# A change to a kernel

A Trainium2 kernel in raw Bass. Each change is traced through the code before it is run; then its result is given, and at the end why.

## The inputs

The reference program's inputs, by name, type and shape:

~~~text
x: float32 [1250, 128]
src: int32 [20000]
dst: int32 [20000]
edge_attr_50: float32 [20000, 50]
edge_weight: float32 [20000]
L0_gnn_f_w0: float32 [50, 128]
L0_gnn_f_b0: float32 [128]
L0_gnn_f_w1: float32 [128, 128]
L0_gnn_f_b1: float32 [128]
L0_gnn_f_w2: float32 [128, 128]
L0_gnn_f_b2: float32 [128]
L0_gnn_f_w3: float32 [128, 128]
L0_gnn_f_b3: float32 [128]
L0_gnn_lin1_w: float32 [128, 128]
L0_gnn_lin2_w: float32 [128, 128]
L0_gnn_lin2_b: float32 [128]
L0_gnn_lin_w: float32 [128, 128]
L0_gnn_lin_b: float32 [128]
~~~

## The kernel

This version passes the check below. Parts that the changes do not touch are left out, as marked.

~~~python
from contextlib import ExitStack
import concourse.bass as bass
from concourse import mybir
NODES, EDGES, FEAT, EDGE_FEAT = 1250, 20000, 128, 50
CUTOFF = 10.0
PI = 3.141592653589793
LN_EPS = 1e-5
TILE = 125
TILES = EDGES // TILE
TILES_PER_GROUP = 4
GROUP = TILE * TILES_PER_GROUP
GROUPS = EDGES // GROUP
PAIRS = GROUPS // 2
PAIR_TILES = 2 * TILES_PER_GROUP
ROWS = 128
NODE_CHUNKS = -(-NODES // ROWS)
NODES_PAD = NODE_CHUNKS * ROWS
FULL_CHUNKS = NODES // ROWS
REST = NODES - FULL_CHUNKS * ROWS
WINDOW = 64
MAX_PASSES = -(-NODES // WINDOW)
AGG_COLS = NODES + WINDOW
ODD_BASE = 64
RAW_GROUPS = 2
GATHER_SLOTS = 4
TURNS = PAIRS // 2
def gnn_layer(nc, lin1_xT, x_nodes, srcT, edge_tables, dst_groups, edge_attrT, w_mlp, w_node, biases, row_b3, row_lin_b, out):
    fp32 = mybir.dt.float32
    int32 = mybir.dt.int32
    ALU = mybir.AluOpType
    ACT = mybir.ActivationFunctionType
    AX_X = mybir.AxisListType.X
    GELU = ACT.Gelu_apprx_tanh
    with ExitStack() as ctx:
        def sb(name, shape, dt=fp32):
            return ctx.enter_context(nc.sbuf_tensor(name, shape, dt))
        def sem(name):
            return ctx.enter_context(nc.semaphore(name))
# ... lines 39 to 43 left out
        row_lin_b_sb = sb("row_lin_b_sb", [1, 4 * FEAT])
        xf_sb = sb("xf_sb", [ROWS, NODE_CHUNKS, FEAT])
        xf_dram = nc.dram_tensor("xf_dram", [NODES, FEAT], fp32, kind="Internal").ap()
# ... lines 47 to 60 left out
        ident = sb("ident", [ROWS, ROWS])
        ones = sb("ones", [GROUPS, ROWS])
# ... lines 63 to 65 left out
        max_span = sb("max_span", [1, 1])
# ... lines 67 to 73 left out
        gathered = sb("gathered", [ROWS, GATHER_SLOTS, TILES_PER_GROUP, FEAT])
        raw_x = sb("raw_x", [ROWS, RAW_GROUPS, TILES_PER_GROUP, FEAT])
        raw_xT = sb("raw_xT", [FEAT, RAW_GROUPS, TILES_PER_GROUP * ROWS])
# ... lines 77 to 79 left out
        pre4 = sb("pre4", [TILE, 2, TILES_PER_GROUP, FEAT])
        h4 = sb("h4", [TILE, 2, TILES_PER_GROUP, FEAT])
        messages = sb("messages", [TILE, 4, TILES_PER_GROUP, FEAT])
# ... lines 83 to 85 left out
        nodeT = sb("nodeT", [FEAT, NODES_PAD])
# ... lines 87 to 93 left out
        def bank(name):
            return ctx.enter_context(nc.psum_tensor(name, [128, 512], fp32))
        ps1 = [bank("ps1_even"), bank("ps1_odd")]
        ps23 = [bank("ps23_even"), bank("ps23_odd")]
        ps4 = [bank("ps4_even"), bank("ps4_odd")]
        ps_agg = [bank("ps_agg_even"), bank("ps_agg_odd")]
        chunk_cuts = ((0, 4), (4, 8), (8, NODE_CHUNKS))
        xf_bank = (ps4[0], ps4[1], ps_agg[1])
        pieces = ((0, 2), (2, 6), (6, NODE_CHUNKS))
        node_bank = (ps1[0], ps1[1], ps23[0])
        out_bank = (ps23[1], ps4[0], ps4[1])
# ... lines 105 to 108 left out
        xT_sb = lin1_xT_sb[:, FEAT:FEAT + NODES_PAD]
# ... lines 110 to 115 left out
        src_loaded = sem("src_loaded")
# ... lines 117 to 122 left out
        raw_copied = sem("raw_copied")
        raw_product = sem("raw_product")
        xf_product = sem("xf_product")
        xf_copied = sem("xf_copied")
        xf_stored = sem("xf_stored")
        out_stored = sem("out_stored")
        consts_ready = sem("consts_ready")
# ... lines 130 to 142 left out
        act4_done = sem("act4_done")
        bias4_done = sem("bias4_done")
        hit_done = sem("hit_done")
        message_done = sem("message_done")
        group_begun = sem("group_begun")
        scatter_done = sem("scatter_done")
        agg_added = sem("agg_added")
        gather_landed = [sem(f"gather_landed_{s}") for s in range(GATHER_SLOTS)]
# ... lines 151 to 158 left out
        message_credit = GATHER_SLOTS
        agg_credit = 2
# ... lines 161 to 164 left out
            def load_edges(pair, slot):
                for b in range(2):
                    sp.dma_start(edge_in[b * ODD_BASE:b * ODD_BASE + EDGE_FEAT, slot, :],
                                 edge_attrT[bass.ds(pair, 1), b, :, :].rearrange("o f e -> (o f) e"))\
                        .then_inc(edge_loaded[slot], 16)
# ... lines 170 to 202 left out
        def _(pool):
            nc.gpsimd.iota(iota_i[:, :], pattern=[[1, MAX_PASSES * WINDOW]], base=0, channel_multiplier=0)\
                .then_inc(consts_ready, 1)
            nc.gpsimd.memset(ones[:, :], 1.0).then_inc(consts_ready, 1)
            nc.gpsimd.memset(ident[:, :], 0.0).then_inc(consts_ready, 1)
            pool.wait_ge(consts_ready, 3)
            nc.gpsimd.affine_select(out=ident[:, :], in_=ident[:, :], compare_op=ALU.not_equal, fill=1.0,
                                    base=0, pattern=[[-1, ROWS]], channel_multiplier=1).then_inc(consts_ready, 1)
            pool.wait_ge(src_loaded, 16)
            for g in range(RAW_GROUPS):
                for t in range(TILES_PER_GROUP):
# ... lines 214 to 221 left out
            with pool.Fori(0, passes) as r:
                for g in range(RAW_GROUPS, GROUPS):
                    b = g % GATHER_SLOTS
                    pool.wait_ge(message_done, r * GROUPS + g + 1)
                    pool.sem_inc(group_begun, 1)
                    for t in range(TILES_PER_GROUP):
# ... lines 228 to 233 left out
        def _(act):
# ... lines 235 to 241 left out
            for k, (c0, c1) in enumerate(chunk_cuts):
                act.wait_ge(xf_product, k + 1)
                nc.scalar.activation(xf_sb[:, c0:c1, :], xf_bank[k][:, 0:(c1 - c0) * FEAT]
                                     .rearrange("p (c f) -> p c f", f=FEAT), ACT.Copy).then_inc(xf_copied, 1)
            act.dma_start(w_node_sb[:, :, :], w_node).then_inc(late_loaded, 16)
            act.dma_start(row_lin_b_sb[:, :], row_lin_b).then_inc(late_loaded, 16)
            def gelu(out_ap, in_ap, layer, done):
                if layer is None:
                    nc.scalar.activation(out_ap, in_ap, GELU).then_inc(done, 1)
                else:
                    nc.scalar.activation(out_ap, in_ap, GELU, bias=biases_sb[:, layer:layer + 1]).then_inc(done, 1)
            act.wait_ge(w_loaded, 48)
            def gelu1(before, p, b):
                act.wait_ge(l1_done, before * 4 + (2 * p + b + 1))
                gelu(h1[:, b, :], ps1[b][:, 0:GROUP], 0, act1_done)
            def gelu2(before, p, b):
                act.wait_ge(l2_done, before * 4 + (2 * p + b + 1))
                gelu(h2[:, b, :], ps23[b][:, 0:GROUP], 1, act2_done)
            def gelu3(before, p, b):
                act.wait_ge(l3_done, before * 4 + (2 * p + b + 1))
                gelu(h3[:, b, :], ps23[b][:, 0:GROUP], 2, act3_done)
            def gelu4(before, p, b):
                act.wait_ge(bias4_done, before * 4 + (2 * p + b + bias4_credit + 1))
                gelu(h4[:, b, :, :], pre4[:, b, :, :], None, act4_done)
            def copy_raw(r, g):
                act.wait_ge(raw_turned, r * RAW_GROUPS + g + 1)
                nc.scalar.activation(raw_xT[:, g, :], ps_agg[g][:, :], ACT.Copy).then_inc(raw_copied, 1)
            for b in range(2):
                act.wait_ge(l1_done, b + 1)
                gelu(h1[:, b, :], ps1[b][:, 0:GROUP], 0, act1_done)
            act.wait_ge(passes_ready, 1)
            passes = act.value_load(passes_i[0:1, 0:1], min_val=1, max_val=MAX_PASSES)
            with act.Fori(0, passes) as r:
# ... lines 275 to 281 left out
                copy_raw(r, 0)
                copy_raw(r, 1)
                gelu4(first, 0, 0)
                gelu2(first, 1, 0)
                gelu2(first, 1, 1)
                gelu4(first, 0, 1)
                gelu1(first, 2, 0)
                gelu1(first, 2, 1)
                gelu3(first, 1, 0)
                gelu3(first, 1, 1)
                with act.Fori(0, TURNS - 1) as j:
                    before = r * TURNS + j
                    for p in (2, 3):
                        gelu4(before, p - 1, 0)
                        gelu2(before, p, 0)
                        gelu2(before, p, 1)
                        gelu4(before, p - 1, 1)
                        gelu1(before, p + 1, 0)
                        gelu1(before, p + 1, 1)
                        gelu3(before, p, 0)
                        gelu3(before, p, 1)
                last = r * TURNS + (TURNS - 1)
                gelu4(last, 1, 0)
                gelu4(last, 1, 1)
            def node_gelu(k):
                n0, n1 = pieces[k][0] * ROWS, pieces[k][1] * ROWS
                act.wait_ge(node2_done, k + 1)
                gelu(nodeT[:, n0:n1], node_bank[k][:, 0:n1 - n0], 3, node_gelu_done)
            def root(k):
                c0, c1 = pieces[k]
                act.wait_ge(var_done, k + 1)
                nc.scalar.activation(std[:, c0:c1].rearrange("p (c o) -> p c o", o=1), mean_var[:, c0:c1, 1:2],
                                     ACT.Sqrt, bias=eps[:, 0:1]).then_inc(std_done, 1)
# ... lines 315 to 329 left out
        def _(pe):
# ... lines 331 to 340 left out
            pe.wait_ge(consts_ready, 4)
            pe.wait_ge(diag_ready, 2)
            nc.tensor.matmul(ps_agg[0][:, 0:2 * GROUPS], ones[0:GROUPS, :],
                             diag[:, :, :].rearrange("p a g -> p (a g)"), start=True, stop=True).then_inc(rows_ready, 1)
            pe.wait_ge(w_loaded, 48)
            def layer1(loads, slot):
                pe.wait_ge(edge_loaded[slot], loads)
                for b in range(2):
                    rows = slice(b * ODD_BASE, b * ODD_BASE + EDGE_FEAT)
                    nc.tensor.matmul(ps1[b][:, 0:GROUP], w0[b], edge_in[rows, slot, :],
                                     start=True, stop=True).then_inc(l1_done, 1)
# ... lines 352 to 354 left out
            with pe.Fori(0, passes) as r:
                def layer2(before, p, b):
                    pe.wait_ge(act1_done, before * 4 + (2 * p + b + 1))
                    nc.tensor.matmul(ps23[b][:, 0:GROUP], w_mlp_sb[:, 1, :], h1[:, b, :],
                                     start=True, stop=True).then_inc(l2_done, 1)
                def layer3(before, p, b):
                    pe.wait_ge(act2_done, before * 4 + (2 * p + b + 1))
                    nc.tensor.matmul(ps23[b][:, 0:GROUP], w_mlp_sb[:, 2, :], h2[:, b, :],
                                     start=True, stop=True).then_inc(l3_done, 1)
                def layer4(before, p, b):
                    g = before * 4 + (2 * p + b)
                    pe.wait_ge(act3_done, g + 1)
                    pe.wait_ge(bias4_done, g + (bias4_credit - 1))
                    for t in range(TILES_PER_GROUP):
                        last = nc.tensor.matmul(ps4[b][0:TILE, t * FEAT:(t + 1) * FEAT],
                                                h3[:, b, t * TILE:(t + 1) * TILE], w_mlp_sb[:, 3, :],
                                                start=True, stop=True)
                    last.then_inc(l4_done, 1)
                def next_layer1(before, p):
                    layer1(before * 32 + 32 * ((p + 1) // 2 + 1), (p + 1) % 2)
                def scatter(before, p, b):
                    g, slot = before * 4 + (2 * p + b), (2 * p + b) % 4
                    pe.wait_ge(message_done, g + (message_credit + 1))
                    pe.wait_ge(agg_added, g + (agg_credit - 1))
                    for t in range(TILES_PER_GROUP):
                        last = nc.tensor.matmul(ps_agg[b][:, 0:WINDOW], messages[:, slot, t, :],
                                                onehot[:, p % 2, b * TILES_PER_GROUP + t, :],
                                                start=(t == 0), stop=(t == TILES_PER_GROUP - 1))
                    last.then_inc(scatter_done, 1)
                def turn_raw(g):
                    pe.wait_ge(raw_landed[g], 16 * TILES_PER_GROUP)
                    pe.wait_ge(agg_added, r * GROUPS + agg_credit)
                    for t in range(TILES_PER_GROUP):
                        last = nc.tensor.matmul(ps_agg[g][:, t * ROWS:(t + 1) * ROWS], raw_x[:, g, t, :], ident[:, :],
                                                start=True, stop=True)
                    last.then_inc(raw_turned, 1)
                def lin1_raw(g):
                    pe.wait_ge(raw_copied, r * RAW_GROUPS + g + 1)
                    for t in range(TILES_PER_GROUP):
                        last = nc.tensor.matmul(ps_agg[g][:, t * FEAT:(t + 1) * FEAT],
                                                raw_xT[:, g, t * ROWS:(t + 1) * ROWS], lin1_sb, start=True, stop=True)
                    last.then_inc(raw_product, 1)
                first = r * TURNS
# ... lines 398 to 402 left out
                turn_raw(0)
                turn_raw(1)
                layer4(first, 0, 0)
                layer2(first, 1, 0)
                layer4(first, 0, 1)
                layer2(first, 1, 1)
                next_layer1(first, 1)
                lin1_raw(0)
                lin1_raw(1)
                layer3(first, 1, 0)
                scatter(first, 0, 0)
                layer3(first, 1, 1)
                scatter(first, 0, 1)
                with pe.Fori(0, TURNS - 1) as j:
                    before = r * TURNS + j
                    for p in (2, 3):
                        layer4(before, p - 1, 0)
                        layer2(before, p, 0)
                        layer4(before, p - 1, 1)
                        layer2(before, p, 1)
                        next_layer1(before, p)
                        layer3(before, p, 0)
                        scatter(before, p - 1, 0)
                        layer3(before, p, 1)
                        scatter(before, p - 1, 1)
                last = r * TURNS + (TURNS - 1)
                layer4(last, 1, 0)
                layer4(last, 1, 1)
                pe.wait_ge(late_loaded, 32)
                pe.wait_ge(bias4_done, r * GROUPS + (GROUPS + bias4_credit))
                for k, (c0, c1) in enumerate(pieces):
                    nc.tensor.matmul(out_bank[k][:, 0:(c1 - c0) * FEAT], ones[0:1, :],
                                     row_lin_b_sb[:, 0:(c1 - c0) * FEAT], start=True, stop=False)
                    for c in range(c0, c1):
                        nc.tensor.matmul(out_bank[k][:, (c - c0) * FEAT:(c - c0 + 1) * FEAT],
                                         xT_sb[:, c * ROWS:(c + 1) * ROWS], ident[:, :], start=False, stop=False)
                for b in range(2):
                    scatter(last, 1, b)
            pe.wait_ge(agg_added, passes * GROUPS + agg_credit)
            pe.wait_ge(act1_done, passes * GROUPS + 2)
            def lin2(k):
                n0, n1 = pieces[k][0] * ROWS, pieces[k][1] * ROWS
                nc.tensor.matmul(node_bank[k][:, 0:n1 - n0], w_node_sb[:, 0, :], aggT[:, n0:n1],
                                 start=True, stop=True).then_inc(node2_done, 1)
            def lin(k):
                c0, c1 = pieces[k]
                pe.wait_ge(node_gelu_done, k + 1)
                for c in range(c0, c1):
                    last = nc.tensor.matmul(out_bank[k][:, (c - c0) * FEAT:(c - c0 + 1) * FEAT],
                                            nodeT[:, c * ROWS:(c + 1) * ROWS], w_node_sb[:, 1, :],
                                            start=False, stop=(c == c1 - 1))
                last.then_inc(node3_done, 1)
# ... lines 455 to 459 left out
        def _(dve):
            steps = [0]
            def chain(ins):
                steps[0] += 1
                ins.then_inc(setup_step, 1)
                dve.wait_ge(setup_step, steps[0])
# ... lines 466 to 476 left out
            dve.wait_ge(consts_ready, 4)
            nc.vector.tensor_scalar(diag[:, 0, :], ident[0:GROUPS, 0:GROUPS], lo_hi[:, 0:1], None, ALU.mult).then_inc(diag_ready, 1)
            nc.vector.tensor_scalar(diag[:, 1, :], ident[0:GROUPS, 0:GROUPS], span[:, 0:1], None, ALU.mult).then_inc(diag_ready, 1)
            dist = tables[0:TILE, 1, :].bitcast(fp32)
            dve.wait_ge(tables_loaded, 16)
# ... lines 482 to 485 left out
            chain(nc.vector.tensor_scalar(inside[:, :], dist, 0.0, 0.5, ALU.is_ge, ALU.mult))
            dve.wait_ge(rows_ready, 1)
            starts = iota_f[0:1, :].rearrange("p (w n) -> p w n", n=WINDOW)[:, :, 0:1]
            chain(nc.vector.tensor_reduce(max_span[:, :], ps_agg[0][0:1, GROUPS:2 * GROUPS], axis=AX_X, op=ALU.max))
# ... lines 490 to 493 left out
            chain(nc.vector.tensor_tensor(
                base_raw[:, :, :], starts.to_broadcast((1, MAX_PASSES, GROUPS)),
                ps_agg[0][0:1, 0:GROUPS].rearrange("p (o g) -> p o g", o=1).to_broadcast((1, MAX_PASSES, GROUPS)),
# ... lines 497 to 499 left out
            chain(nc.vector.tensor_tensor(
                dst_rel[:, :].rearrange("p (g t) -> p g t", t=TILES_PER_GROUP),
                dst_f[:, :].rearrange("p (g t) -> p g t", t=TILES_PER_GROUP),
                ps_agg[0][0:TILE, 0:GROUPS].rearrange("p (g o) -> p g o", o=1)
                .to_broadcast((TILE, GROUPS, TILES_PER_GROUP)), ALU.subtract))
            nc.vector.tensor_tensor(inside[:, :], inside[:, :], not_above[:, :], ALU.mult).then_inc(agg_added, agg_credit)
            dve.wait_ge(cosine_ready, 1)
            chain(nc.vector.tensor_scalar(half_cos[:, :], cosine[:, :], 1.0, None, ALU.add))
            chain(nc.vector.tensor_tensor(cut[:, :], half_cos[:, :], inside[:, :], ALU.mult))
            dve.wait_ge(passes_ready, 1)
            passes = dve.value_load(passes_i[0:1, 0:1], min_val=1, max_val=MAX_PASSES)
            dve.wait_ge(w_loaded, 48)
            with dve.Fori(0, passes) as r:
                nodes = iota_f[0:TILE, bass.ds(r * WINDOW, WINDOW)].rearrange("p (o n) -> p o n", o=1)\
                    .to_broadcast((TILE, PAIR_TILES, WINDOW))
                def add_bias4(before, p, b):
                    dve.wait_ge(l4_done, before * 4 + (2 * p + b + 1))
                    nc.vector.tensor_tensor(
                        pre4[:, b, :, :], ps4[b][0:TILE, :].rearrange("p (t f) -> p t f", f=FEAT),
                        row_b3_sb[:, :].rearrange("p (o f) -> p o f", o=1).to_broadcast((TILE, TILES_PER_GROUP, FEAT)),
                        ALU.add).then_inc(bias4_done, 1)
                def weigh_onehot(before, turn, p):
                    tiles = bass.ds(turn * (2 * PAIR_TILES) + p * PAIR_TILES, PAIR_TILES)
                    dst = dst_rel[:, tiles].rearrange("p (t o) -> p t o", o=1).to_broadcast((TILE, PAIR_TILES, WINDOW))
                    factor = cut[:, tiles].rearrange("p (t o) -> p t o", o=1).to_broadcast((TILE, PAIR_TILES, WINDOW))
                    nc.vector.tensor_tensor(hit[:, :, :], dst, nodes, ALU.is_equal).then_inc(hit_done, 1)
                    dve.wait_ge(hit_done, before * 2 + (p + 1))
                    nc.vector.tensor_tensor(onehot[:, p % 2, :, :], hit[:, :, :], factor, ALU.mult)
                def message(before, p, b, rows_of_x):
                    dve.wait_ge(act4_done, before * 4 + (2 * p + b + 1))
                    nc.vector.tensor_tensor(messages[:, (2 * p + b) % 4, :, :], h4[:, b, :, :], rows_of_x, ALU.mult)\
                        .then_inc(message_done, 1)
                def message_raw(g):
                    dve.wait_ge(raw_product, r * RAW_GROUPS + g + 1)
                    message(first, 0, g, ps_agg[g][0:TILE, :].rearrange("p (t f) -> p t f", f=FEAT))
                def message_xf(before, p, b, landed):
                    slot = (2 * p + b) % 4
                    dve.wait_ge(gather_landed[slot], landed)
                    message(before, p, b, gathered[0:TILE, slot, :, :])
                def add_windows(before, p):
                    cols = [dve.value_load(base_col[0:1, bass.ds(before * 4 + (2 * p + b), 1)], min_val=0, max_val=NODES)
                            for b in range(2)]
                    for b in range(2):
                        dve.wait_ge(scatter_done, before * 4 + (2 * p + b + 1))
                        dve.wait_ge(agg_added, before * 4 + (agg_credit + 2 * p + b))
                        window = aggT[:, bass.ds(cols[b], WINDOW)]
                        nc.vector.tensor_tensor(window, window, ps_agg[b][:, 0:WINDOW], ALU.add).then_inc(agg_added, 1)
                first = r * TURNS
                weigh_onehot(first, 0, 0)
                add_bias4(first, 0, 0)
                add_bias4(first, 0, 1)
                for g in range(RAW_GROUPS):
                    message_raw(g)
                add_windows(first, 0)
                with dve.Fori(0, TURNS - 1) as j:
                    before = r * TURNS + j
                    for p in (1, 2):
                        add_bias4(before, p, 0)
                        weigh_onehot(before, j, p)
                        add_bias4(before, p, 1)
                        for b in range(2):
                            message_xf(before, p, b, r * (64 * TURNS) + j * 64 + 64 if p == 1
                                       else r * (64 * (TURNS - 1)) + j * 64 + 64)
                        add_windows(before, p)
                last = r * TURNS + (TURNS - 1)
                add_bias4(last, 1, 0)
                weigh_onehot(last, TURNS - 1, 1)
                add_bias4(last, 1, 1)
                for b in range(2):
                    message_xf(last, 1, b, r * (64 * TURNS) + 64 * TURNS)
                add_windows(last, 1)
            ln = [0]
            def ln_chain(ins):
                ln[0] += 1
                ins.then_inc(ln_step, 1)
                dve.wait_ge(ln_step, ln[0])
            def variance(k):
                c0, c1 = pieces[k]
                dve.wait_ge(node3_done, k + 1)
                for c in range(c0, c1):
                    last = nc.vector.bn_stats(stats[:, c, :], out_bank[k][:, (c - c0) * FEAT:(c - c0 + 1) * FEAT])
                ln_chain(last)
                for c in range(c0, c1):
                    last = nc.vector.bn_aggr(mean_var[:, c, :], stats[:, c, :])
                last.then_inc(var_done, 1)
            def invert(k):
                c0, c1 = pieces[k]
                dve.wait_ge(std_done, k + 1)
                ln_chain(nc.vector.reciprocal(rstd[:, c0:c1], std[:, c0:c1]))
            def normalise(k):
                c0, c1 = pieces[k]
                for c in range(c0, c1):
                    last = nc.vector.tensor_scalar(normed[:, c, :], out_bank[k][:, (c - c0) * FEAT:(c - c0 + 1) * FEAT],
                                                   mean_var[:, c, 0:1], rstd[:, c:c + 1], ALU.subtract, ALU.mult)
                last.then_inc(normed_done[k], 1)
# ... lines 595 to 606 left out
_INS = ["lin1_xT", "x_nodes", "srcT", "edge_tables", "dst_groups", "edge_attrT", "w_mlp", "w_node", "biases",
        "row_b3", "row_lin_b"]
def kernel(**inputs):
    import numpy as np
    import concourse.bacc as bacc
    from concourse.bass_utils import run_bass_kernel_spmd
    get = {name: np.asarray(a) for name, a in inputs.items()}
    w = {name[len("L0_gnn_"):]: a for name, a in get.items() if name.startswith("L0_gnn_")}
    def per_edge(a):
        return np.pad(a.reshape(TILES, TILE).T, ((0, ROWS - TILE), (0, 0)))
    w0 = np.zeros((FEAT, FEAT), np.float32)
    w0[0:EDGE_FEAT] = w["f_w0"]
    w0[ODD_BASE:ODD_BASE + EDGE_FEAT] = w["f_w0"]
    data = {
        "lin1_xT": np.concatenate([w["lin1_w"], get["x"].T], axis=1), "x_nodes": get["x"],
        "srcT": per_edge(get["src"]),
        "edge_tables": np.stack([per_edge(get["dst"]), per_edge(get["edge_weight"]).view(np.int32)], axis=1),
        "dst_groups": get["dst"].reshape(GROUPS, GROUP),
        "edge_attrT": get["edge_attr_50"].reshape(PAIRS, 2, GROUP, EDGE_FEAT).transpose(0, 1, 3, 2),
        "w_mlp": np.stack([w0, w["f_w1"], w["f_w2"], w["f_w3"]], axis=1),
        "w_node": np.stack([w["lin2_w"], w["lin_w"]], axis=1),
        "biases": np.stack([w["f_b0"], w["f_b1"], w["f_b2"], w["lin2_b"]], axis=1),
        "row_b3": w["f_b3"].reshape(1, FEAT),
        "row_lin_b": np.tile(w["lin_b"], 4).reshape(1, 4 * FEAT),
    }
    nc = bacc.Bacc("TRN2", target_bir_lowering=False, num_devices=1)
    arrays, args = {}, []
    for name in _INS:
        a = np.ascontiguousarray(data[name])
        arrays[f"in_{name}"] = a
        args.append(nc.dram_tensor(f"in_{name}", a.shape, mybir.dt.from_np(a.dtype), kind="ExternalInput").ap())
    args.append(nc.dram_tensor("out_0", (NODES, FEAT), mybir.dt.float32, kind="ExternalOutput").ap())
    gnn_layer(nc, *args)
    result = run_bass_kernel_spmd(nc, [arrays], core_ids=[0])
    return result.results[0]["out_0"]
~~~

## The check

Each version is built for the chip and then run in the instruction-level simulator with its race detector on. The run must end, and the outputs must be finite and agree with the reference within bounds. A version can fail by a data race, a semaphore race, a deadlock, NaN or inf, wrong values, a read of memory that it has not written, or a refusal by the build. The simulator fills memory that was never written with NaN and refuses most reads of bytes that still belong to an earlier tile.

## Change 1, to the kernel above

~~~diff
--- before.py
+++ after.py
@@ -24,9 +24,15 @@
 RAW_GROUPS = 2
 GATHER_SLOTS = 4
 TURNS = PAIRS // 2
-def gnn_layer(nc, lin1_xT, x_nodes, srcT, edge_tables, dst_groups, edge_attrT, w_mlp, w_node, biases, row_b3, row_lin_b, out):
+PICK_TILE = TILES_PER_GROUP - 1
+PICKS = PAIRS - 1
+LAST_TURN = TURNS - 2
+def gathers_of(g):
+    return TILES_PER_GROUP - g % 2
+def gnn_layer(nc, lin1_xT, x_nodes, srcT, edge_tables, picked_src, dst_groups, edge_attrT, w_mlp, w_node, biases, row_b3, row_lin_b, out):
     fp32 = mybir.dt.float32
     int32 = mybir.dt.int32
+    bf16 = mybir.dt.bfloat16
     ALU = mybir.AluOpType
     ACT = mybir.ActivationFunctionType
     AX_X = mybir.AxisListType.X
@@ -77,12 +83,19 @@
         h1 = sb("h1", [FEAT, 2, GROUP])
         h2 = sb("h2", [FEAT, 2, GROUP])
         h3 = sb("h3", [FEAT, 2, GROUP])
-        pre4 = sb("pre4", [TILE, 2, TILES_PER_GROUP, FEAT])
-        h4 = sb("h4", [TILE, 2, TILES_PER_GROUP, FEAT])
+        pre4 = sb("pre4", [TILE, 4, TILES_PER_GROUP, FEAT])
+        h4 = sb("h4", [TILE, 4, TILES_PER_GROUP, FEAT])
         messages = sb("messages", [TILE, 4, TILES_PER_GROUP, FEAT])
         hit = sb("hit", [TILE, PAIR_TILES, WINDOW])
         onehot = sb("onehot", [TILE, 2, PAIR_TILES, WINDOW])
         aggT = sb("aggT", [FEAT, AGG_COLS])
+        picked_i = sb("picked_i", [ROWS, PICKS, TILE], int32)
+        picked_f = sb("picked_f", [ROWS, PICKS, TILE])
+        node_ids_i = sb("node_ids_i", [ROWS, NODE_CHUNKS], int32)
+        node_ids = sb("node_ids", [ROWS, NODE_CHUNKS])
+        xf_parts = sb("xf_parts", [ROWS, NODE_CHUNKS, 3, FEAT], bf16)
+        xf_rest = sb("xf_rest", [ROWS, NODE_CHUNKS, FEAT])
+        pick = sb("pick", [ROWS, NODE_CHUNKS, TILE], bf16)
         nodeT = sb("nodeT", [FEAT, NODES_PAD])
         stats = sb("stats", [ROWS, NODE_CHUNKS, 6])
         mean_var = sb("mean_var", [ROWS, NODE_CHUNKS, 2])
@@ -96,9 +109,11 @@
         ps1 = [bank("ps1_even"), bank("ps1_odd")]
         ps23 = [bank("ps23_even"), bank("ps23_odd")]
         ps4 = [bank("ps4_even"), bank("ps4_odd")]
-        ps_agg = [bank("ps_agg_even"), bank("ps_agg_odd")]
+        ps_agg = bank("ps_agg")
+        ps_pick = bank("ps_pick")
+        ps_raw = (ps_agg, ps_pick)
         chunk_cuts = ((0, 4), (4, 8), (8, NODE_CHUNKS))
-        xf_bank = (ps4[0], ps4[1], ps_agg[1])
+        xf_bank = (ps4[0], ps4[1], ps_pick)
         pieces = ((0, 2), (2, 6), (6, NODE_CHUNKS))
         node_bank = (ps1[0], ps1[1], ps23[0])
         out_bank = (ps23[1], ps4[0], ps4[1])
@@ -113,6 +128,11 @@
         pad_zeroed = sem("pad_zeroed")
         groups_loaded = sem("groups_loaded")
         tables_loaded = sem("tables_loaded")
+        picked_loaded = sem("picked_loaded")
+        parts_ready = sem("parts_ready")
+        pick_ready = sem("pick_ready")
+        pick_done = sem("pick_done")
+        pick_summed = sem("pick_summed")
         src_loaded = sem("src_loaded")
         w_loaded = sem("w_loaded")
         late_loaded = sem("late_loaded")
@@ -205,7 +225,9 @@
                 .then_inc(consts_ready, 1)
             nc.gpsimd.memset(ones[:, :], 1.0).then_inc(consts_ready, 1)
             nc.gpsimd.memset(ident[:, :], 0.0).then_inc(consts_ready, 1)
-            pool.wait_ge(consts_ready, 3)
+            nc.gpsimd.iota(node_ids_i[:, :], pattern=[[ROWS, NODE_CHUNKS]], base=0, channel_multiplier=1)\
+                .then_inc(consts_ready, 1)
+            pool.wait_ge(consts_ready, 4)
             nc.gpsimd.affine_select(out=ident[:, :], in_=ident[:, :], compare_op=ALU.not_equal, fill=1.0,
                                     base=0, pattern=[[-1, ROWS]], channel_multiplier=1).then_inc(consts_ready, 1)
             pool.wait_ge(src_loaded, 16)
@@ -224,7 +246,7 @@
                     b = g % GATHER_SLOTS
                     pool.wait_ge(message_done, r * GROUPS + g + 1)
                     pool.sem_inc(group_begun, 1)
-                    for t in range(TILES_PER_GROUP):
+                    for t in range(gathers_of(g)):
                         tile = g * TILES_PER_GROUP + t
                         nc.gpsimd.indirect_dma_start(
                             out=gathered[0:TILE, b, t, :], out_offset=None, in_=xf_dram[:, :],
@@ -245,6 +267,8 @@
                                      .rearrange("p (c f) -> p c f", f=FEAT), ACT.Copy).then_inc(xf_copied, 1)
             act.dma_start(w_node_sb[:, :, :], w_node).then_inc(late_loaded, 16)
             act.dma_start(row_lin_b_sb[:, :], row_lin_b).then_inc(late_loaded, 16)
+            act.dma_start(picked_i[:, :, :].rearrange("p k e -> p (k e)"), picked_src.to_broadcast((ROWS, PICKS * TILE)))\
+                .then_inc(picked_loaded, 16)
             def gelu(out_ap, in_ap, layer, done):
                 if layer is None:
                     nc.scalar.activation(out_ap, in_ap, GELU).then_inc(done, 1)
@@ -262,10 +286,11 @@
                 gelu(h3[:, b, :], ps23[b][:, 0:GROUP], 2, act3_done)
             def gelu4(before, p, b):
                 act.wait_ge(bias4_done, before * 4 + (2 * p + b + bias4_credit + 1))
-                gelu(h4[:, b, :, :], pre4[:, b, :, :], None, act4_done)
+                slot = (2 * p + b) % 4
+                gelu(h4[:, slot, :, :], pre4[:, slot, :, :], None, act4_done)
             def copy_raw(r, g):
                 act.wait_ge(raw_turned, r * RAW_GROUPS + g + 1)
-                nc.scalar.activation(raw_xT[:, g, :], ps_agg[g][:, :], ACT.Copy).then_inc(raw_copied, 1)
+                nc.scalar.activation(raw_xT[:, g, :], ps_raw[g][:, :], ACT.Copy).then_inc(raw_copied, 1)
             for b in range(2):
                 act.wait_ge(l1_done, b + 1)
                 gelu(h1[:, b, :], ps1[b][:, 0:GROUP], 0, act1_done)
@@ -279,30 +304,26 @@
                 gelu1(first, 1, 1)
                 gelu3(first, 0, 0)
                 gelu3(first, 0, 1)
-                copy_raw(r, 0)
-                copy_raw(r, 1)
-                gelu4(first, 0, 0)
-                gelu2(first, 1, 0)
-                gelu2(first, 1, 1)
-                gelu4(first, 0, 1)
-                gelu1(first, 2, 0)
-                gelu1(first, 2, 1)
-                gelu3(first, 1, 0)
-                gelu3(first, 1, 1)
-                with act.Fori(0, TURNS - 1) as j:
-                    before = r * TURNS + j
-                    for p in (2, 3):
-                        gelu4(before, p - 1, 0)
-                        gelu2(before, p, 0)
-                        gelu2(before, p, 1)
-                        gelu4(before, p - 1, 1)
-                        gelu1(before, p + 1, 0)
-                        gelu1(before, p + 1, 1)
-                        gelu3(before, p, 0)
-                        gelu3(before, p, 1)
-                last = r * TURNS + (TURNS - 1)
-                gelu4(last, 1, 0)
-                gelu4(last, 1, 1)
+                def pair(before, p):
+                    gelu4(before, p - 1, 0)
+                    gelu2(before, p, 0)
+                    gelu2(before, p, 1)
+                    gelu4(before, p - 1, 1)
+                    gelu1(before, p + 1, 0)
+                    gelu1(before, p + 1, 1)
+                    if p == 1:
+                        copy_raw(r, 0)
+                        copy_raw(r, 1)
+                    gelu3(before, p, 0)
+                    gelu3(before, p, 1)
+                for p in (1, 2, 3):
+                    pair(first, p)
+                with act.Fori(0, LAST_TURN) as j:
+                    pair(r * TURNS + j, 4)
+                    pair(r * TURNS + j, 5)
+                last = r * TURNS + LAST_TURN
+                gelu4(last, 3, 0)
+                gelu4(last, 3, 1)
             def node_gelu(k):
                 n0, n1 = pieces[k][0] * ROWS, pieces[k][1] * ROWS
                 act.wait_ge(node2_done, k + 1)
@@ -338,9 +359,9 @@
                     last = nc.tensor.matmul(xf_bank[k][:, (c - c0) * FEAT:(c - c0 + 1) * FEAT],
                                             xT_sb[:, c * ROWS:(c + 1) * ROWS], lin1_sb, start=True, stop=True)
                 last.then_inc(xf_product, 1)
-            pe.wait_ge(consts_ready, 4)
+            pe.wait_ge(consts_ready, 5)
             pe.wait_ge(diag_ready, 2)
-            nc.tensor.matmul(ps_agg[0][:, 0:2 * GROUPS], ones[0:GROUPS, :],
+            nc.tensor.matmul(ps_agg[:, 0:2 * GROUPS], ones[0:GROUPS, :],
                              diag[:, :, :].rearrange("p a g -> p (a g)"), start=True, stop=True).then_inc(rows_ready, 1)
             pe.wait_ge(w_loaded, 48)
             def layer1(loads, slot):
@@ -375,69 +396,87 @@
                 def scatter(before, p, b):
                     g, slot = before * 4 + (2 * p + b), (2 * p + b) % 4
                     pe.wait_ge(message_done, g + (message_credit + 1))
-                    pe.wait_ge(agg_added, g + (agg_credit - 1))
+                    pe.wait_ge(agg_added, before * 4 + (2 * p + agg_credit))
                     for t in range(TILES_PER_GROUP):
-                        last = nc.tensor.matmul(ps_agg[b][:, 0:WINDOW], messages[:, slot, t, :],
+                        last = nc.tensor.matmul(ps_agg[:, b * WINDOW:(b + 1) * WINDOW], messages[:, slot, t, :],
                                                 onehot[:, p % 2, b * TILES_PER_GROUP + t, :],
                                                 start=(t == 0), stop=(t == TILES_PER_GROUP - 1))
                     last.then_inc(scatter_done, 1)
                 def turn_raw(g):
                     pe.wait_ge(raw_landed[g], 16 * TILES_PER_GROUP)
                     pe.wait_ge(agg_added, r * GROUPS + agg_credit)
+                    pe.wait_ge(message_done, r * GROUPS + message_credit)
                     for t in range(TILES_PER_GROUP):
-                        last = nc.tensor.matmul(ps_agg[g][:, t * ROWS:(t + 1) * ROWS], raw_x[:, g, t, :], ident[:, :],
+                        last = nc.tensor.matmul(ps_raw[g][:, t * ROWS:(t + 1) * ROWS], raw_x[:, g, t, :], ident[:, :],
                                                 start=True, stop=True)
                     last.then_inc(raw_turned, 1)
                 def lin1_raw(g):
                     pe.wait_ge(raw_copied, r * RAW_GROUPS + g + 1)
                     for t in range(TILES_PER_GROUP):
-                        last = nc.tensor.matmul(ps_agg[g][:, t * FEAT:(t + 1) * FEAT],
+                        last = nc.tensor.matmul(ps_raw[g][:, t * FEAT:(t + 1) * FEAT],
                                                 raw_xT[:, g, t * ROWS:(t + 1) * ROWS], lin1_sb, start=True, stop=True)
                     last.then_inc(raw_product, 1)
+                def pick_rows(before, turn, p):
+                    pe.wait_ge(parts_ready, 1)
+                    pe.wait_ge(pick_ready, r * PICKS + turn * 2 + p)
+                    pe.wait_ge(message_done, before * 4 + (2 * p + message_credit))
+                    for c in range(NODE_CHUNKS):
+                        last = nc.tensor.matmul(ps_pick[0:TILE, 0:3 * FEAT], pick[:, c, :],
+                                                xf_parts[:, c, :, :].rearrange("p a f -> p (a f)"),
+                                                start=(c == 0), stop=(c == NODE_CHUNKS - 1))
+                    last.then_inc(pick_done, 1)
+                def add_residual(k):
+                    c0, c1 = pieces[k]
+                    nc.tensor.matmul(out_bank[k][:, 0:(c1 - c0) * FEAT], ones[0:1, :],
+                                     row_lin_b_sb[:, 0:(c1 - c0) * FEAT], start=True, stop=False)
+                    for c in range(c0, c1):
+                        nc.tensor.matmul(out_bank[k][:, (c - c0) * FEAT:(c - c0 + 1) * FEAT],
+                                         xT_sb[:, c * ROWS:(c + 1) * ROWS], ident[:, :], start=False, stop=False)
+                def pair(before, turn, p):
+                    layer4(before, p - 1, 0)
+                    layer2(before, p, 0)
+                    layer4(before, p - 1, 1)
+                    layer2(before, p, 1)
+                    next_layer1(before, p)
+                    if p == 1:
+                        turn_raw(0)
+                        turn_raw(1)
+                    elif p == 2:
+                        lin1_raw(0)
+                        lin1_raw(1)
+                    else:
+                        pick_rows(before, turn, p - 2)
+                    layer3(before, p, 0)
+                    if p >= 2:
+                        scatter(before, p - 2, 0)
+                    layer3(before, p, 1)
+                    if p >= 2:
+                        scatter(before, p - 2, 1)
                 first = r * TURNS
                 layer2(first, 0, 0)
                 layer2(first, 0, 1)
                 next_layer1(first, 0)
                 layer3(first, 0, 0)
                 layer3(first, 0, 1)
-                turn_raw(0)
-                turn_raw(1)
-                layer4(first, 0, 0)
-                layer2(first, 1, 0)
-                layer4(first, 0, 1)
-                layer2(first, 1, 1)
-                next_layer1(first, 1)
-                lin1_raw(0)
-                lin1_raw(1)
-                layer3(first, 1, 0)
-                scatter(first, 0, 0)
-                layer3(first, 1, 1)
-                scatter(first, 0, 1)
-                with pe.Fori(0, TURNS - 1) as j:
-                    before = r * TURNS + j
-                    for p in (2, 3):
-                        layer4(before, p - 1, 0)
-                        layer2(before, p, 0)
-                        layer4(before, p - 1, 1)
-                        layer2(before, p, 1)
-                        next_layer1(before, p)
-                        layer3(before, p, 0)
-                        scatter(before, p - 1, 0)
-                        layer3(before, p, 1)
-                        scatter(before, p - 1, 1)
-                last = r * TURNS + (TURNS - 1)
-                layer4(last, 1, 0)
-                layer4(last, 1, 1)
+                for p in (1, 2, 3):
+                    pair(first, 0, p)
+                with pe.Fori(0, LAST_TURN) as j:
+                    pair(r * TURNS + j, j, 4)
+                    pair(r * TURNS + j, j, 5)
+                last = r * TURNS + LAST_TURN
+                layer4(last, 3, 0)
+                layer4(last, 3, 1)
+                pick_rows(last, LAST_TURN, 2)
                 pe.wait_ge(late_loaded, 32)
+                add_residual(0)
+                scatter(last, 2, 0)
                 pe.wait_ge(bias4_done, r * GROUPS + (GROUPS + bias4_credit))
-                for k, (c0, c1) in enumerate(pieces):
-                    nc.tensor.matmul(out_bank[k][:, 0:(c1 - c0) * FEAT], ones[0:1, :],
-                                     row_lin_b_sb[:, 0:(c1 - c0) * FEAT], start=True, stop=False)
-                    for c in range(c0, c1):
-                        nc.tensor.matmul(out_bank[k][:, (c - c0) * FEAT:(c - c0 + 1) * FEAT],
-                                         xT_sb[:, c * ROWS:(c + 1) * ROWS], ident[:, :], start=False, stop=False)
-                for b in range(2):
-                    scatter(last, 1, b)
+                add_residual(1)
+                scatter(last, 2, 1)
+                add_residual(2)
+                pick_rows(last, LAST_TURN, 3)
+                scatter(last, 3, 0)
+                scatter(last, 3, 1)
             pe.wait_ge(agg_added, passes * GROUPS + agg_credit)
             pe.wait_ge(act1_done, passes * GROUPS + 2)
             def lin2(k):
@@ -474,7 +513,7 @@
             nc.vector.tensor_reduce(lo_hi[:, 0:1], dstg_f[:, :], axis=AX_X, op=ALU.min)
             chain(nc.vector.tensor_reduce(lo_hi[:, 1:2], dstg_f[:, :], axis=AX_X, op=ALU.max))
             chain(nc.vector.tensor_tensor(span[:, :], lo_hi[:, 1:2], lo_hi[:, 0:1], ALU.subtract))
-            dve.wait_ge(consts_ready, 4)
+            dve.wait_ge(consts_ready, 5)
             nc.vector.tensor_scalar(diag[:, 0, :], ident[0:GROUPS, 0:GROUPS], lo_hi[:, 0:1], None, ALU.mult).then_inc(diag_ready, 1)
             nc.vector.tensor_scalar(diag[:, 1, :], ident[0:GROUPS, 0:GROUPS], span[:, 0:1], None, ALU.mult).then_inc(diag_ready, 1)
             dist = tables[0:TILE, 1, :].bitcast(fp32)
@@ -486,26 +525,35 @@
             chain(nc.vector.tensor_scalar(inside[:, :], dist, 0.0, 0.5, ALU.is_ge, ALU.mult))
             dve.wait_ge(rows_ready, 1)
             starts = iota_f[0:1, :].rearrange("p (w n) -> p w n", n=WINDOW)[:, :, 0:1]
-            chain(nc.vector.tensor_reduce(max_span[:, :], ps_agg[0][0:1, GROUPS:2 * GROUPS], axis=AX_X, op=ALU.max))
+            chain(nc.vector.tensor_reduce(max_span[:, :], ps_agg[0:1, GROUPS:2 * GROUPS], axis=AX_X, op=ALU.max))
             chain(nc.vector.tensor_scalar(pass_needed[:, :], starts.rearrange("p w o -> p (w o)"), max_span[:, 0:1],
                                           None, ALU.is_le))
             chain(nc.vector.tensor_reduce(passes_f[:, :], pass_needed[:, :], axis=AX_X, op=ALU.add))
             nc.vector.tensor_copy(passes_i[:, :], passes_f[:, :]).then_inc(passes_ready, 1)
             chain(nc.vector.tensor_tensor(
                 base_raw[:, :, :], starts.to_broadcast((1, MAX_PASSES, GROUPS)),
-                ps_agg[0][0:1, 0:GROUPS].rearrange("p (o g) -> p o g", o=1).to_broadcast((1, MAX_PASSES, GROUPS)),
+                ps_agg[0:1, 0:GROUPS].rearrange("p (o g) -> p o g", o=1).to_broadcast((1, MAX_PASSES, GROUPS)),
                 ALU.add))
             nc.vector.tensor_scalar(base_col[:, :], base_raw[:, :, :].rearrange("p w g -> p (w g)"), float(NODES),
                                     None, ALU.min)
             chain(nc.vector.tensor_tensor(
                 dst_rel[:, :].rearrange("p (g t) -> p g t", t=TILES_PER_GROUP),
                 dst_f[:, :].rearrange("p (g t) -> p g t", t=TILES_PER_GROUP),
-                ps_agg[0][0:TILE, 0:GROUPS].rearrange("p (g o) -> p g o", o=1)
+                ps_agg[0:TILE, 0:GROUPS].rearrange("p (g o) -> p g o", o=1)
                 .to_broadcast((TILE, GROUPS, TILES_PER_GROUP)), ALU.subtract))
             nc.vector.tensor_tensor(inside[:, :], inside[:, :], not_above[:, :], ALU.mult).then_inc(agg_added, agg_credit)
             dve.wait_ge(cosine_ready, 1)
             chain(nc.vector.tensor_scalar(half_cos[:, :], cosine[:, :], 1.0, None, ALU.add))
             chain(nc.vector.tensor_tensor(cut[:, :], half_cos[:, :], inside[:, :], ALU.mult))
+            nc.vector.tensor_copy(node_ids[:, :], node_ids_i[:, :])
+            dve.wait_ge(xf_copied, 3)
+            chain(nc.vector.tensor_copy(xf_parts[:, :, 0, :], xf_sb[:, :, :]))
+            chain(nc.vector.tensor_tensor(xf_rest[:, :, :], xf_sb[:, :, :], xf_parts[:, :, 0, :], ALU.subtract))
+            chain(nc.vector.tensor_copy(xf_parts[:, :, 1, :], xf_rest[:, :, :]))
+            nc.vector.tensor_tensor(xf_parts[:, :, 2, :], xf_rest[:, :, :], xf_parts[:, :, 1, :], ALU.subtract)\
+                .then_inc(parts_ready, 1)
+            dve.wait_ge(picked_loaded, 16)
+            chain(nc.vector.tensor_copy(picked_f[:, :, :], picked_i[:, :, :]))
             dve.wait_ge(passes_ready, 1)
             passes = dve.value_load(passes_i[0:1, 0:1], min_val=1, max_val=MAX_PASSES)
             dve.wait_ge(w_loaded, 48)
@@ -515,7 +563,7 @@
                 def add_bias4(before, p, b):
                     dve.wait_ge(l4_done, before * 4 + (2 * p + b + 1))
                     nc.vector.tensor_tensor(
-                        pre4[:, b, :, :], ps4[b][0:TILE, :].rearrange("p (t f) -> p t f", f=FEAT),
+                        pre4[:, (2 * p + b) % 4, :, :], ps4[b][0:TILE, :].rearrange("p (t f) -> p t f", f=FEAT),
                         row_b3_sb[:, :].rearrange("p (o f) -> p o f", o=1).to_broadcast((TILE, TILES_PER_GROUP, FEAT)),
                         ALU.add).then_inc(bias4_done, 1)
                 def weigh_onehot(before, turn, p):
@@ -527,47 +575,67 @@
                     nc.vector.tensor_tensor(onehot[:, p % 2, :, :], hit[:, :, :], factor, ALU.mult)
                 def message(before, p, b, rows_of_x):
                     dve.wait_ge(act4_done, before * 4 + (2 * p + b + 1))
-                    nc.vector.tensor_tensor(messages[:, (2 * p + b) % 4, :, :], h4[:, b, :, :], rows_of_x, ALU.mult)\
+                    slot = (2 * p + b) % 4
+                    nc.vector.tensor_tensor(messages[:, slot, :, :], h4[:, slot, :, :], rows_of_x, ALU.mult)\
                         .then_inc(message_done, 1)
                 def message_raw(g):
                     dve.wait_ge(raw_product, r * RAW_GROUPS + g + 1)
-                    message(first, 0, g, ps_agg[g][0:TILE, :].rearrange("p (t f) -> p t f", f=FEAT))
-                def message_xf(before, p, b, landed):
-                    slot = (2 * p + b) % 4
-                    dve.wait_ge(gather_landed[slot], landed)
-                    message(before, p, b, gathered[0:TILE, slot, :, :])
+                    message(first, 0, g, ps_raw[g][0:TILE, :].rearrange("p (t f) -> p t f", f=FEAT))
+                def messages_xf(before, turn, p, even_landed, odd_landed):
+                    slot = 2 * p % 4
+                    dve.wait_ge(gather_landed[slot], even_landed)
+                    message(before, p, 0, gathered[0:TILE, slot, :, :])
+                    dve.wait_ge(pick_done, r * PICKS + turn * 2 + p)
+                    nc.vector.tensor_reduce(
+                        gathered[0:TILE, slot + 1, PICK_TILE, :].rearrange("p (f o) -> p f o", o=1),
+                        ps_pick[0:TILE, 0:3 * FEAT].rearrange("p (a f) -> p f a", f=FEAT),
+                        axis=AX_X, op=ALU.add).then_inc(pick_summed, 1)
+                    dve.wait_ge(pick_summed, r * PICKS + turn * 2 + p)
+                    dve.wait_ge(gather_landed[slot + 1], odd_landed)
+                    message(before, p, 1, gathered[0:TILE, slot + 1, :, :])
+                def build_pick(turn, p):
+                    row = picked_f[:, bass.ds(turn * 2 + (p - 1), 1), :].to_broadcast((ROWS, NODE_CHUNKS, TILE))
+                    ids = node_ids[:, :].rearrange("p (c o) -> p c o", o=1).to_broadcast((ROWS, NODE_CHUNKS, TILE))
+                    nc.vector.tensor_tensor(pick[:, :, :], row, ids, ALU.is_equal).then_inc(pick_ready, 1)
                 def add_windows(before, p):
                     cols = [dve.value_load(base_col[0:1, bass.ds(before * 4 + (2 * p + b), 1)], min_val=0, max_val=NODES)
                             for b in range(2)]
                     for b in range(2):
-                        dve.wait_ge(scatter_done, before * 4 + (2 * p + b + 1))
+                        dve.wait_ge(scatter_done, before * 4 + (2 * p + 2))
                         dve.wait_ge(agg_added, before * 4 + (agg_credit + 2 * p + b))
                         window = aggT[:, bass.ds(cols[b], WINDOW)]
-                        nc.vector.tensor_tensor(window, window, ps_agg[b][:, 0:WINDOW], ALU.add).then_inc(agg_added, 1)
+                        nc.vector.tensor_tensor(window, window, ps_agg[:, b * WINDOW:(b + 1) * WINDOW], ALU.add).then_inc(agg_added, 1)
+                def pair(before, turn, p):
+                    add_bias4(before, p - 1, 0)
+                    add_bias4(before, p - 1, 1)
+                    weigh_onehot(before, turn, p - 2)
+                    if p == 2:
+                        message_raw(0)
+                        message_raw(1)
+                    else:
+                        m = p // 2 - 1
+                        if p % 2:
+                            even = r * (64 * TURNS) + turn * 64 + 64 * (m + 1)
+                            odd = r * (48 * TURNS) + turn * 48 + 48 * (m + 1)
+                        else:
+                            even = r * (64 * (TURNS - 1)) + turn * 64 + 64 * m
+                            odd = r * (48 * (TURNS - 1)) + turn * 48 + 48 * m
+                        messages_xf(before, turn, p - 2, even, odd)
+                    build_pick(turn, p - 1)
+                    add_windows(before, p - 2)
                 first = r * TURNS
-                weigh_onehot(first, 0, 0)
                 add_bias4(first, 0, 0)
                 add_bias4(first, 0, 1)
-                for g in range(RAW_GROUPS):
-                    message_raw(g)
-                add_windows(first, 0)
-                with dve.Fori(0, TURNS - 1) as j:
-                    before = r * TURNS + j
-                    for p in (1, 2):
-                        add_bias4(before, p, 0)
-                        weigh_onehot(before, j, p)
-                        add_bias4(before, p, 1)
-                        for b in range(2):
-                            message_xf(before, p, b, r * (64 * TURNS) + j * 64 + 64 if p == 1
-                                       else r * (64 * (TURNS - 1)) + j * 64 + 64)
-                        add_windows(before, p)
-                last = r * TURNS + (TURNS - 1)
-                add_bias4(last, 1, 0)
-                weigh_onehot(last, TURNS - 1, 1)
-                add_bias4(last, 1, 1)
-                for b in range(2):
-                    message_xf(last, 1, b, r * (64 * TURNS) + 64 * TURNS)
-                add_windows(last, 1)
+                pair(first, 0, 2)
+                pair(first, 0, 3)
+                with dve.Fori(0, LAST_TURN) as j:
+                    pair(r * TURNS + j, j, 4)
+                    pair(r * TURNS + j, j, 5)
+                last = r * TURNS + LAST_TURN
+                pair(last, LAST_TURN, 4)
+                weigh_onehot(last, LAST_TURN, 3)
+                messages_xf(last, LAST_TURN, 3, r * (64 * TURNS) + 64 * TURNS, r * (48 * TURNS) + 48 * TURNS)
+                add_windows(last, 3)
             ln = [0]
             def ln_chain(ins):
                 ln[0] += 1
@@ -604,7 +672,7 @@
             normalise(0)
             invert(2)
             normalise(2)
-_INS = ["lin1_xT", "x_nodes", "srcT", "edge_tables", "dst_groups", "edge_attrT", "w_mlp", "w_node", "biases",
+_INS = ["lin1_xT", "x_nodes", "srcT", "edge_tables", "picked_src", "dst_groups", "edge_attrT", "w_mlp", "w_node", "biases",
         "row_b3", "row_lin_b"]
 def kernel(**inputs):
     import numpy as np
@@ -621,6 +689,7 @@
         "lin1_xT": np.concatenate([w["lin1_w"], get["x"].T], axis=1), "x_nodes": get["x"],
         "srcT": per_edge(get["src"]),
         "edge_tables": np.stack([per_edge(get["dst"]), per_edge(get["edge_weight"]).view(np.int32)], axis=1),
+        "picked_src": get["src"].reshape(PAIRS, PAIR_TILES, TILE)[1:, PAIR_TILES - 1].reshape(1, PICKS * TILE),
         "dst_groups": get["dst"].reshape(GROUPS, GROUP),
         "edge_attrT": get["edge_attr_50"].reshape(PAIRS, 2, GROUP, EDGE_FEAT).transpose(0, 1, 3, 2),
         "w_mlp": np.stack([w0, w["f_w1"], w["f_w2"], w["f_w3"]], axis=1),
~~~

### Trace

1. Hunks in order.
 - Constants: PICK_TILE=3, PICKS=19, LAST_TURN=8; `gathers_of` gives 4 for even groups, 3 for odd.
 - SBUF: `pre4`, `h4` go to 4 slots; new `picked_i/f`, `node_ids(_i)`, `xf_parts` (bf16), `xf_rest`, `pick` (bf16).
 - PSUM: `ps_agg` pair becomes one `ps_agg` plus `ps_pick`; `ps_raw` names both.
 - Semaphores: `picked_loaded`, `parts_ready`, `pick_ready`, `pick_done`, `pick_summed`.
 - Pool: fifth `consts_ready` increment; fewer gathers for odd groups.
 - ACT: one more DMA, slot change in `gelu4`, loop re-staged.
 - PE: scatter columns, `pick_rows`, `add_residual`, re-staging with scatter two pairs behind.
 - DVE: bf16 split, pick build, pick sum, re-staging.
 - Host: `picked_src`.

2. Space and legality. Growth per partition: 2×9500 + 7680 + 5120 + 2500 + 2×4096 + 80, about 42.6 KB. The printed large buffers are each 4 to 10 KB, so the total looks well below the roughly 208 KiB the Trainium skill's SBUF page gives, though hidden buffers prevent an exact sum. PSUM stays at 8 banks. The pick matmul writes [125, 384] fp32, inside one 512-column bank, with bf16 on both operands. `tensor_reduce` has one PSUM input. GpSimd touches only SBUF.

3. Data of the pick. `src.reshape(20, 8, 125)[1:, 7]` is the last tile of pairs 1 to 19, that is group 2P+1, tile 3, exactly the tile `gathers_of` drops. `node_ids` at partition p, chunk c is 128c+p, matching `xf_sb`. The one-hot selects one row; three bf16 parts are residuals, so their fp32 sum restores nearly all of the 24-bit mantissa. Could padded nodes put NaN into 0×NaN? The copies `xf_bank[k][:, ...]` cover all 128 rows of every chunk, and the earlier matmul already consumed the padded `xT_sb`; `pad_zeroed` exists, its wait is not printed.

4. Setup order. Pool waits 4, then the select gives 5; the printed PE and DVE waits are both raised to 5. `node_ids` follows that wait. The split waits `xf_copied` 3 (ACT increments three times), and chains each read-after-write; `parts_ready` rides on the third part, last in DVE order. `picked_f` waits `picked_loaded` 16. ACT issues that DMA before its gelus and after waits only on `xf_product` in the printed lines, so DVE waiting there closes no printed cycle.

5. Gather counts. Slot 2 gets g=2,6,…,38: 10×64; slot 3: 10×48; slot 0: g=4,…,36: 9×64; slot 1: 9×48. DVE p=3, turn 0: m=0, `even`=64, `odd`=48. p=4, j=0: m=1, 64 and 48. p=5, j=7: m=1, 7·64+128=576, the ninth load, for P=17. Tail: P=18 asks 8·64+64=576 of slot 0, the ninth; P=19 asks 640 and 480. Pass offsets use TURNS and TURNS−1 rightly. Slot reuse: g=7 waits `message_done` 8 = credit 4 + messages 0..3, so message 3 has read slot 3. The reduce writes tile 3, which no odd DMA touches.

6. Pick indices. `build_pick(turn, p-1)` uses row 2·turn+p−2 for pair 2·turn+p−1. Calls: pair 1 and 2 in the prologue, 3..18 in the loop, 19 in `pair(last, 8, 4)`: 19 builds. `pick_rows`: P=1 at p=3, 2..17 in the loop, then 18 and 19. Waits `r*19 + P` match. Can `pick` be overwritten while PE reads it? The build of P+1 comes after `messages_xf` of P, which waits `pick_done` P; that closes it.

7. `ps_pick` reuse. `pick_rows` P waits `message_done` ≥ 40r+2P+4, so both messages of pair P−1 are done, including the reduce ahead of the odd one, and for P=1 the raw read of `ps_raw[1]`. In the next pass `turn_raw` waits `message_done` ≥ 40r+4, all earlier messages. At r=0 ACT's early read of `xf_bank[2]` precedes the `act3_done` that `layer4(first,0,0)` waits for; the Trainium skill's TensorE page says ACT is strict FIFO. The sum is read after a wait on `pick_summed`.

8. One `ps_agg` bank for both windows. Does the b=1 `start=True` damage b=0? The Trainium skill's PSUM page says such a matmul clears bits over the bank, not data; the b=0 group has issued its fourth matmul already, and no later matmul adds to it. Does DVE read while PE writes b=1? `scatter_done` ≥ 40r+2P+2 is now asked for both windows. Does PE start the next pair early? Both scatters wait `agg_added` ≥ 40r+2P+2, meaning both adds of pair P−1. Scatter 0 also waits message 0, the last reader of the raw product there.

9. Four-slot buffers. `add_bias4` of pair Q writes the slot of Q−2; DVE had already waited `act4_done` of Q−2 for its messages in the preceding `pair`. `gelu4` Q waits `bias4_done` Q, issued after those messages read `h4`. `messages` and `onehot` slots of P were used by P−2, whose scatters `add_windows` awaited.

10. Deadlock, prologue. PE p=1: `layer4(0)` uses gelu3(0); `turn_raw` before `layer3(1)`; ACT p=1 does gelu4(0), gelu2(1), gelu1(2), `copy_raw`, gelu3(1). gelu1(2) needs `next_layer1(1)`, issued before `turn_raw`. PE p=2 `lin1_raw` needs `raw_copied`, available. DVE p=2: bias of pair 1 from PE p=2's `layer4`, then raw messages, pick 1, windows awaiting scatter 0, which needs those messages. No cycle. The issuer of the 4 message credits is not printed; Pool and scatter already depended on it.

11. Middle and last. In PE pair p, pick p−2 needs DVE's preceding pair's messages and build; those need PE's preceding pair only. Tail: pick 18 needs build 18 (DVE j=7, p=5). Scatter 18 even needs bias 19, whose `layer4(last,3)` is issued earlier. Build 19 follows messages 18; pick 19 comes before scatter 19. `add_residual(0)` writes `ps23[1]` after all gelu3; 1 and 2 follow the `bias4_done` wait.

12. `next_layer1` at p=5, j=7: pair 20, slot 0, 7·32+128=352, the eleventh load, as the old p=3 at turn 8 gave. Counts agree.

13. No fault emerges. The riskiest new access is PE's overwrite of `ps_pick`, closed by `pe.wait_ge(message_done, before * 4 + (2 * p + message_credit))`. Remaining doubt lies in unprinted lines (credit issuer, pad wait). The forecast is a pass.

Verdict before the run: it passes the check (chance of passing: 84 in 100).

### Result

The version passed the check.

## Why change 1 passed

A near version failed with a data race:

~~~text
RaceCondition: Single-core race (core 0)
READ(gathered) without proper synchronization with prior op WRITE(gathered) that updates gather_landed_2 to 16, but this READ only waited on gather_landed_2 >= 0. The prior op is SDMA packets on SWDGE queue 0 (qPoolDynamic) engines 0,1,2,3,4 (#8 on engine 0).
Prior Instruction I-207 :  PL DMACopy out=[dt.float32@gathered_set+1024:[[2048, 125], [1, 128]]] in=[dt.float32@xf_dram_set:[[128, 1250], [1, 128]], dt.int32@src_idx_set+8:[[160, 125], [1, 1]], R[Pool_last_index_205]] queue=qPoolDynamic mode=Copy oob_is_err=True cce_op=AluOpType.bypass single_packet=False ant_dge_precooked=False  update:S[gather_landed_2]+=16
[cut]
~~~

From that version to this one:

~~~diff
--- before.py
+++ after.py
@@ -616,5 +616,6 @@
                         m = p // 2 - 1
                         if p % 2:
-                            even, odd = r * (64 * TURNS) + turn * 64 + 64 * m, r * (48 * TURNS) + turn * 48 + 48 * m
+                            even = r * (64 * TURNS) + turn * 64 + 64 * (m + 1)
+                            odd = r * (48 * TURNS) + turn * 48 + 48 * (m + 1)
                         else:
                             even = r * (64 * (TURNS - 1)) + turn * 64 + 64 * m
~~~

The easiest place to break was the running count for the gathers. `gather_landed[2]` never returns to zero, so each wait needs the total through the load being read. In `pair(first, 0, 3)`, m = 3//2 − 1 = 0 and `messages_xf` reads pair 1 from slot 2. `even = r * (64 * TURNS) + turn * 64 + 64 * (m + 1)` asks for 64: four gathers of 16 each. The odd slot asks for 48, three gathers, with tile 3 coming from the pick sum.

The near version used `64 * m`, so the same read asked for 0. Its message shows exactly that: a READ of `gathered` that "only waited on gather_landed_2 >= 0" against I-207, whose destination offset 1024 = 2·512 is slot 2, tile 0. The cut message does not print the reading instruction; likely it is pair 1's even message. Only these two assignments differ between the versions.

The deciding rule is in the message: a read must be ordered after the write, here by a wait for the count the write brings. The Trainium skill's DMA page agrees that only the full increment means all data landed. The even-p branch keeps plain `m`, since slot 0's first load is pair 2, where m = 1.

The trace in hindsight. The forecast was right. Step 5 decided it: its 64/48 at p=3, 576 for P=17 and P=18, and 640/480 for P=19 recount correctly. Step 13 named the `ps_pick` overwrite as riskiest instead; its guard holds too.

Step 11 is false in "those need PE's preceding pair only": those messages also wait on `act4_done` and, for pairs 1 and later, `gather_landed`. No cycle follows.

Step 4's "after waits only on `xf_product`" says nothing of the ACT lines left out before that loop. Step 2's space total and step 3's pad zeroing also rested on left-out lines, as did step 10's message credits. The pass settles these for the build and simulator; the chip was not run.

To carry over. When a loop is re-staged around a semaphore that keeps counting, recompute the wait for the first trip of each slot: a wait that comes to 0 there protects nothing. Check each branch against the first load of its own slot.
